# A change to a kernel

A Trainium2 kernel in raw Bass. Each change is traced through the code before it is run; then its result is given, and at the end why.

## The inputs

From the reference program:

~~~python
kernel_name = 'mk_seq_preln_d2_jaxref_r8_5be24e'
~~~

The reference program's inputs, by name, type and shape:

~~~text
L0_attn_hidden_states: float32 [4, 256, 512]
L0_attn_in_proj_w: float32 [18560, 512]
L0_attn_conv_w: float32 [10240, 1, 4]
L0_attn_conv_b: float32 [10240]
L0_attn_dt_bias: float32 [128]
L0_attn_A_log: float32 [128]
L0_attn_D: float32 [128]
L0_attn_norm_w: float32 [8192]
L0_attn_out_proj_w: float32 [512, 8192]
L0_ffn_c1_w: float32 [16, 512]
L0_ffn_c2_w: float32 [1792, 16]
L0_ffn_w1: float32 [1792, 512]
L0_ffn_w2t: float32 [1792, 512]
L1_attn_Wq_c: float32 [192, 512]
L1_attn_bq_c: float32 [192]
L1_attn_Wq_up: float32 [6144, 192]
L1_attn_bq_up: float32 [6144]
L1_attn_Wkv_c: float32 [128, 512]
L1_attn_bkv_c: float32 [128]
L1_attn_Wkv_up: float32 [8192, 64]
L1_attn_bkv_up: float32 [8192]
L1_attn_Wo: float32 [512, 128]
L1_attn_bo: float32 [512]
L1_ffn_weight: float32 [512, 512]
L1_ffn_bias: float32 [512]
L1_ffn_centroids: float32 [64, 512]
L1_ffn_assignments: int32 [512]
~~~

## The kernel

This version passes the check below. Parts that the changes do not touch are left out, as marked.

~~~python
from contextlib import ExitStack
import concourse.bass as bass
from concourse import mybir
ALU = mybir.AluOpType
ACT = mybir.ActivationFunctionType
F32 = mybir.dt.float32
BF16 = mybir.dt.bfloat16
F32R = mybir.dt.float32r
I32 = mybir.dt.int32
AX_X = mybir.AxisListType.X
P = 128
D = 512
KD = D // P
TOK = 1024
NB, SEQ = 4, 256
CH = 128
NU = TOK // CH
HALF = TOK // 2
# ... lines 19 to 25 left out
EPS = 1e-5
F1, SP1 = 1792, 32
FT1 = F1 // P
QF = F1 // 4
NF = 2 * FT1
RANK = 16
NH, QL, KVL, DN, DR, DV = 32, 192, 64, 128, 64, 128
# ... lines 33 to 38 stand in the diff
BCAT = 4
QUERY_AT = {2: (0, 2), 3: (0, 3), 4: (1, 0), 5: (1, 1), 7: (1, 2)}
QUERY_AT.update({2 * NB * i + v: (i + (v > 1), j) for i in range(1, NPAIR) for v, j in ((1, 3), (3, 0), (5, 1), (7, 2))
                 if i + (v > 1) < NPAIR})
WO_TO = ((A, C, E, T), (Y0, Y1, T, S))
class Link:
    def __init__(self, eng, sem):
        self.eng, self.sem, self.at, self.n = eng, sem, 0, 0
    def __call__(self, ins):
        self.n += 1
        ins.then_inc(self.sem, 1)
        self.eng.wait_ge(self.sem, self.at + self.n)
def bass_layers(nc, d, out):
    with ExitStack() as ctx:
# ... lines 53 to 56 left out
        PS = ctx.enter_context(nc.psum_tensor("PS", [P, 8, 512], F32))
        x = sb("x", [P, KD, TOK])
        sq = sb("sq", [P, KD, TOK])
        xnh = sb("xnh", [P, KD, TOK], F32R)
        xnl = sb("xnl", [P, KD, TOK], F32R)
# ... lines 62 to 68 left out
        identF, causal, onesD, ones = (cst[:, n * P:(n + 1) * P] for n in range(4))
# ... lines 70 to 115 left out
        r2.at = early
        dtv, dte, dtu, dtm, dtl, cum = (r2(TOK) for _ in range(6))
        logs = r2(TOK)
# ... lines 119 to 123 left out
        xn = r(KD, TOK)
        sdn = r(TOK)
        LNW = r.at
        r = Room()
        r.at = LNW
# ... lines 129 to 140 left out
        hs = r(2, HALF)
        r = Room()
        r.at = LNW
        w_qc = r(KD, QL)
        w_kvc = r(KD, P)
        projected = r.at
        bq = r(2)
        bkv = r(1)
        bv = r(NH)
        bvs = r(1)
# ... lines 151 to 158 stand in the diff
        qcB = r(TOK)
        kv = r(TOK)
        rounded_off = r.at
        osum = r(TOK)
        lasting = r.at
        kvT = r(NU, KVL)
        w_v = r(2, DV)
# ... lines 166 to 171 stand in the diff
        mxv = r(4, 2)
# ... lines 173 to 179 stand in the diff
        bd = r(KD)
        asg = r(D, dt=I32)
        iop = r(1)
        assert r.at <= projected
        r.at = chosen
        w_d = r(KD, D)
        asf = r(D)
        oneh = r(D)
        assert r.at <= rounded_off
        r.at = lasting
        lg = r(HALF)
        es = r(NU, NC)
        cmx = r(NU)
        csum = r(NU)
        hit = r(NU, NC)
        qsel = r(NU)
        diag = r(NU, P)
        csel = r(1)
        rsel = r(KD)
        qrow = r(TOK)
# ... lines 200 to 210 stand in the diff
        def query_bank(i, j):
            return C if i == 0 and j == 1 else A
        def half(h):
            return slice(h * HALF, (h + 1) * HALF)
        def col(n):
            return slice(n * P, (n + 1) * P)
        def chunk(h, c):
            return slice(h * HALF + c * P, h * HALF + (c + 1) * P)
        def in_chunks(v):
            return v.rearrange("p k (c t) -> p k c t", t=P)
        def wide_row(first, at):
            return PS[:, first:first + 4, at:at + P].unsqueeze(1).to_broadcast([P, KD, 4, P])
# ... lines 223 to 251 left out
        def _(sp):
# ... lines 253 to 258 left out
            for dst, name in ((prm, "prm"), (prm_bc, "prm_bc")):
                sp.dma_start(dst, d[name]).then_inc(s["prm_in"], 16)
            def w_load(order, block):
                sp.wait_ge(s["wlo"], order)
                sp.dma_start(w_raw, d["w_xg"][block]).then_inc(s["w_in"], 16)
            def wo_load(q):
                sp.wait_ge(s["wolo"], q)
                sp.dma_start(wo_raw, d["w_o"][q]).then_inc(s["wo_in"], 16)
# ... lines 267 to 269 left out
            sp.dma_start(wo_raw, d["w_o"][0]).then_inc(s["wo_in"], 16)
            w_load(1, 1)
            w_load(2, 2)
            sp.wait_ge(s["logs"], 1)
            sp.dma_start(decay, logs).then_inc(s["scr"], 16)
            sp.wait_ge(s["scr"], 16)
            rows(0, 0)
            rows(1, 1)
            def group(g, first=False, final=False):
                for i in range(TPG):
# ... lines 280 to 286 left out
                    sp.wait_ge(s["exps"], 3 * t + 3)
                    if t + 2 < NT:
                        rows(k, t + 2)
                    elif not k:
                        sp.dma_start(x[:, 0:2], d["x"][:, 0:2]).then_inc(s["rows0"], 16)
                    else:
                        for h in range(2):
                            sp.dma_start(x[:, 2:4, half(h)], d["x"][:, 2:4, half(h)]).then_inc(s[f"x_in{h}"], 16)
            groups(group)
            sp.wait_ge(s["c1_set"], 1)
            for n in range(4):
                sp.dma_start(c2[32 * n:32 * n + RANK], d["c2"]).then_inc(s["c2_in"], 16)
            for n in range(4):
# ... lines 300 to 327 stand in the diff
                    for dst, name in ((w_c, "w_c"), (w_d, "w_d"), (bd, "bd"), (asg[0:NC], "asg"), (iop, "iop")):
                        sp.dma_start(dst, d[name]).then_inc(s["d_in"], 16)
            for h, name in enumerate(("x4p", "x4")):
                for m in range(KD):
                    sp.wait_ge(s[name], m + 1)
                    sp.dma_start(out[:, m, half(h)], x[:, m, half(h)]).then_inc(s["out"], 16)
            sp.wait_ge(s["out"], 16 * 2 * KD)
        @block.gpsimd
        def _(po):
            freed_first(po, "pool")
            nc.gpsimd.memset(sumsq, 0.0).then_inc(s["ssz"], 1)
            po.wait_ge(s["ssz"], 1)
            po.wait_ge(s["ln_var"], 2)
            nc.gpsimd.memset(sq[:, :, :], 0.0).then_inc(s["sq_set"], 1)
            def low(order):
                po.wait_ge(s["whi"], order + 1)
                k = (order + 1) % 2
                nc.gpsimd.tensor_tensor(wl[:, k], w_raw, wh[:, k].bitcast(F32), ALU.subtract).then_inc(s["wlo"], 1)
            def from_end(t, k):
                po.wait_ge(s[f"rows{k}"], 16 * (t // 2) + 16)
                end = rowB[:, 2 * k:2 * k + 2].rearrange("p h (b t) -> p b t h", t=SEQ)[:, :, CH - 1]
                nc.gpsimd.tensor_tensor(fromend[:, k], end, aT[:, 0::2, 2 * t:2 * t + 2], ALU.subtract).then_inc(s["fromend"], 1)
            def squares(t):
                po.wait_ge(s["sqd"], t + 2)
                po.wait_ge(s["ssq"], t + 1)
                nc.gpsimd.tensor_tensor(sumsq, sumsq, ysq, ALU.add).then_inc(s["ssq"], 1)
            def z_low(t, k):
                po.wait_ge(s["zhi"], t + 1)
                nc.gpsimd.tensor_tensor(zl[:, k], zt[:, k], zh[:, k].bitcast(F32), ALU.subtract).then_inc(s["zlo"], 1)
            def wo_low(q, low=wol[:, :, :], high=woh[:, :, :]):
                po.wait_ge(s["wohi"], q + 1)
# ... lines 359 to 379 left out
            po.wait_ge(s["ln_l"], 2)
            nc.gpsimd.memset(dtm, 1.0).then_inc(s["dt_set"], 1)
            low(1)
            low(2)
            po.wait_ge(s["dt_sb"], 3)
            groups(group)
            for n in range(2 * KD):
                h, m = divmod(n, KD)
                if n == 0:
                    po.wait_ge(s["rows0"], 16 * (NT // 2) + 16)
                if m == 0:
                    po.wait_ge(s[f"x_in{h}"], 32)
                po.wait_ge(s["ol_m"], n + 1)
                nc.gpsimd.tensor_tensor(x[:, m, half(h)], x[:, m, half(h)], sq[:, m, half(h)], ALU.add).then_inc(s["x1"], 1)
            nc.gpsimd.memset(c2, 0.0)
            nc.gpsimd.memset(c1, 0.0).then_inc(s["c1_set"], 1)
            po.wait_ge(s["c2_in"], 16 * 4)
            nc.gpsimd.tensor_copy(c2r, c2).then_inc(s["c2_r"], 1)
            po.wait_ge(s["c2_r"], 1)
            R = slice(HP, P)
            nc.gpsimd.tensor_tensor(c2r[R], c2[R], c2r[R].bitcast(F32), ALU.subtract).then_inc(s["c2_r"], 1)
            for h in range(2):
                po.wait_ge(s["ln_h"], h + 3)
                nc.gpsimd.tensor_tensor(xnl[:, :, half(h)], xn[:, :, half(h)], xnh[:, :, half(h)].bitcast(F32), ALU.subtract)\
                    .then_inc(s["ln_l"], 1)
            def rest(n, part, high, low):
                k, c = n % 2, slice(part * KD * P, (part + 1) * KD * P)
                po.wait_ge(s[high], n + 1)
                nc.gpsimd.tensor_tensor(wl[:, k, c], w_f[:, k, c], wh[:, k, c].bitcast(F32), ALU.subtract)\
                    .then_inc(s[low], 1)
# ... lines 410 to 419 stand in the diff
        @block.tensor
        def _(pe):
            mm = nc.tensor.matmul
            def narrow(bank, at, ones_of, v, h):
                for k in range(v.shape[1]):
                    for c in range(4):
                        last = mm(PS[32 * c:32 * c + 32, bank, at:at + P], ones_of[:, 0:32], v[:, k, chunk(h, c)],
                                  start=(k == 0), stop=(k == v.shape[1] - 1))
                return last
            def widen(first, at, v):
                for c in range(4):
                    R = slice(32 * c, 32 * c + 1)
                    last = mm(PS[:, first + c, at:at + P], ones[R], v[R], start=True, stop=True)
                return last
            def widen_pair(j, v):
                for q in range(2):
                    c = 2 * q + j
                    R = slice(32 * c, 32 * c + 1)
# ... lines 438 to 472 left out
            def split(bank, terms):
                for n, (ah, al, bh, bl) in enumerate(terms):
                    mm(PS[:, bank], ah, bh, start=(n == 0), stop=False)
                    mm(PS[:, bank], ah, bl, start=False, stop=False)
                    last = mm(PS[:, bank], al, bh, start=False, stop=(n == len(terms) - 1))
                return last
# ... lines 479 to 687 left out
            def down(n):
                k, at = n % 2, n % FT1
# ... lines 690 to 710 left out
            for n in range(NF):
                if n + 1 < NF:
                    hidden(n + 1)
                if n == 0:
                    pe.wait_ge(s["mT"], 2 * NU)
# ... lines 716 to 718 left out
                if n == FT1 + 3:
                    pe.wait_ge(s["ln_m"], 5)
                    widen_pair(0, sdn[:, col(0)]).then_inc(s["rows_w"], 1)
                if n == FT1 + 4:
                    pe.wait_ge(s["rows_w"], 2)
                    widen_pair(1, sdn[:, col(0)]).then_inc(s["ln_mw"], 1)
# ... lines 725 to 727 left out
                if n == FT1 + 9:
                    pe.wait_ge(s["ln_rc"], 5)
                    widen_pair(0, sdn[:, col(2)]).then_inc(s["rows_w"], 1)
                if n == FT1 + 10:
                    pe.wait_ge(s["rows_w"], 3)
                    widen_pair(1, sdn[:, col(2)]).then_inc(s["ln_rw"], 1)
                down(n)
            def latent_A(h, bank):
# ... lines 736 to 742 stand in the diff
            def keys_turned():
# ... lines 744 to 770 stand in the diff
                pe.wait_ge(s["ql"], 4 * i + b // 2 * 2 + hh + 1)
                if w >= 2:
                    pe.wait_ge(s["p_e"], w - 1)
                elif w == 0:
                    pe.wait_ge(s["qc_l"], 3)
                    pe.wait_ge(s["ql"], 2)
                if w == 2 * NB // 2:
                    pe.wait_ge(s["qc_l"], 6)
                for q in range(2):
                    to, c, keys = PS[:, C + w % 2, q * SEQ:(q + 1) * SEQ], col(2 * b + q), slice(b * SEQ, (b + 1) * SEQ)
                    mm(to, qh[i % 2][:, hh, c], kvh[:, keys], start=True, stop=False)
                    mm(to, qh[i % 2][:, hh, c], kvl[:, keys], start=False, stop=False)
                    last = mm(to, ql[i % 2][:, hh, c], kvh[:, keys], start=False, stop=True)
                last.then_inc(s["s_ps"], 1)
            def turn_p(w):
                pe.wait_ge(s["p_n"], w + 1)
# ... lines 787 to 793 stand in the diff
                                                   pr[:, w % 4, q, col(kt)], identF)
                last.then_inc(s["pT_ps"], 1)
            def values(g, i, v):
# ... lines 797 to 818 stand in the diff
                    pe.wait_ge(s["x3"], KD)
                else:
                    pe.wait_ge(s["pT"], NV - 1)
# ... lines 822 to 828 stand in the diff
            mean(2, 1)
            mean_wide(2, 1)
            fold(1)
            latent_B(0, C)
            spread(2, 1)
            latent_kv(0, E)
            spread_wide(2, 1)
# ... lines 836 to 863 stand in the diff
                    pe.wait_ge(s["dn_b"], n - 1)
                project(KD + m if h else C + m % 2, w_d[:, :, col(m)], h).then_inc(s["dn_ps"], 1)
            def logits(h):
                for k in range(KD):
                    for q in range(2):
                        tokens = slice(h * HALF + q * SEQ, h * HALF + (q + 1) * SEQ)
                        last = mm(PS[q * NC:(q + 1) * NC, A, h * SEQ:(h + 1) * SEQ], w_c[:, k], xn[:, k, tokens],
# ... lines 871 to 919 left out
        def _(ac):
# ... lines 921 to 944 left out
            def high(order):
# ... lines 946 to 948 left out
            def fall_of(t, k, hh):
# ... lines 950 to 953 left out
                for u in range(NU):
                    last = act(PS[:, LB + u // 4, col(u % 4)], rowB[:, 2 * k + hh, col(u)], ACT.Relu, scale=-1.0,
                               bias=aT[:, u, 2 * t + hh:2 * t + hh + 1])
# ... lines 957 to 959 left out
            def exp_of(t, k):
                ac.wait_ge(s["fromend"], t + 1)
                ac.wait_ge(s["used"], 3 * t + 3)
                for b in range(NB):
                    for hh in range(2):
                        last = act(PS[:, LB + b // 2, col(2 * hh + b % 2)], rowB[:, 2 * k + hh, col(2 * b + 1)], ACT.Exp,
                                   bias=fromend[:, k, b, hh:hh + 1])
# ... lines 967 to 994 left out
            def group(g, first=False, final=False):
                for i in range(TPG):
# ... lines 997 to 1044 left out
                    if i in (BCAT - 1, BCAT) and not final:
                        ac.wait_ge(s["g_ps"], t + 2)
                        high(x_order(g, i + 1, final) if side == 0 else bc_order(g))
# ... lines 1048 to 1050 left out
                    if k:
                        if not (first and i < 2):
                            ac.wait_ge(s["o_ps"], 2 * t - 2)
                        z_high(t - 1, 0)
                        wo_high(PPG * g + i // 2)
            high(0)
            ac.wait_ge(s["first_in"], 16 * 2)
# ... lines 1058 to 1065 stand in the diff
            for m in range(2):
                c_bc(0, m)
            for q in range(2):
                ac.wait_ge(s["dt_T"], q + 1)
                act(dtT[:, 4 * q:4 * q + 4], PS[:, YB + q].rearrange("p (u h) -> p u h", u=4), ACT.Copy).then_inc(s["dt_sb"], 1)
            high(2)
            th_bc(0, 0)
            ac.wait_ge(s["dt_T"], 3)
            act(aT.rearrange("p (q u) h -> p q (u h)", q=2), pair_of(YB), ACT.Copy).then_inc(s["dt_sb"], 1)
# ... lines 1075 to 1086 left out
            def last_high(h):
                ac.wait_ge(s["o_ps"], 2 * NT - 4)
                ac.wait_ge(s["zd"], NT + h)
                act(zh[:, 1, half(h)], zt[:, 1, half(h)], ACT.Copy).then_inc(s["zhi"], 1)
            def last_root(h):
                ac.wait_ge(s["f0_ps"], h + 1)
                act(sd[:, col(h)], PS[:, LB + h, col(2)], ACT.Sqrt, bias=epsc, scale=1.0 / INTER0).then_inc(s["f0_sd"], 1)
            def t1_high(h, bank):
                ac.wait_ge(s["c1_ps"], h + 1)
                act(t1h[:, half(h)], PS[:, bank], ACT.Copy).then_inc(s["t1h"], 1)
# ... lines 1097 to 1115 left out
            def mask_part(v):
                u, q = divmod(v, 2)
                ac.wait_ge(s["first_ps"], v + 1)
                act(maskT[:, q * FT1 // 2:(q + 1) * FT1 // 2, col(u)],
                    PS[:, Y0:Y0 + 2].rearrange("p q (c t) -> p (q c) t", t=P)[:, 0:FT1 // 2], ACT.Relu).then_inc(s["mT"], 1)
            def rounded(n, part, done):
# ... lines 1122 to 1125 left out
                act(wh[:, k, c], w_f[:, k, c], ACT.Copy).then_inc(s["fw2h" if part else "fw1h"], 1)
            for v in range(2 * NU):
# ... lines 1128 to 1132 left out
                if v in (4, 8):
                    h = v // 4 - 1
                    ac.wait_ge(s["ln_xn"], h + 3)
                    act(xnh[:, :, half(h)], xn[:, :, half(h)], ACT.Copy).then_inc(s["ln_h"], 1)
# ... lines 1137 to 1140 left out
            for n in range(NF):
# ... lines 1142 to 1146 left out
                act(zh[:, n % 2, 0:HALF], hs[:, n % 2], ACT.Copy).then_inc(s["hs_h"], 1)
# ... lines 1148 to 1152 left out
                    square(2, 0)
                if n == FT1 + 7:
                    root(2, 0, T, 2 * P)
            def latent_A(h, bank):
                ac.wait_ge(s["qc_ps"], 3 * h + 1)
                act(qcA[:, half(h)], PS[:, bank], ACT.Identity, bias=bq[:, 0:1]).then_inc(s["qc"], 1)
# ... lines 1159 to 1170 stand in the diff
                ac.wait_ge(s["qc"], 3 * h + 3)
                act(kvh[:, half(h)], kv[:, half(h)], ACT.Copy).then_inc(s["qc_h"], 1)
# ... lines 1173 to 1186 stand in the diff
                    ac.wait_ge(s["pT_ps"], w - 3)
                for q in range(2):
                    last = act(pr[:, w % 4, q], PS[:, C + w % 2, q * SEQ:(q + 1) * SEQ], ACT.Exp,
                               bias=nmx[:, w % 4, q:q + 1], scale=float(DN + DR) ** -0.5,
                               accum_out=rs[:, w % 4, q:q + 1])
                last.then_inc(s["p_e"], 1)
            def copy(w):
                ac.wait_ge(s["pT_ps"], w + 1)
                if w >= 4:
                    ac.wait_ge(s["pv_ps"], w // 2 - 1)
                act(pT[:, w % 4], PS[:, T + w % 2].rearrange("p (a b) -> p a b", a=2), ACT.Copy).then_inc(s["pT"], 1)
# ... lines 1198 to 1207 stand in the diff
            fold(1)
            square(2, 1)
            latent_B(0, C)
            root(2, 1, Y0)
# ... lines 1212 to 1237 stand in the diff
            def dense(m):
                ac.wait_ge(s["dn_ps"], m + 1)
                act(dn[:, m, half(0)], PS[:, C + m % 2], ACT.Identity, bias=bd[:, m:m + 1]).then_inc(s["dn_b"], 1)
            act(sdn[:, HALF:HALF + 1], epsc, ACT.Sqrt)
            mean(3, 0, A)
            square(3, 0)
            root(3, 0, A)
            mean(3, 1, Y0)
# ... lines 1246 to 1257 left out
        def _(ve):
            V = nc.vector
            freed_first(ve, "dve")
            tt, ts, stt = V.tensor_tensor, V.tensor_scalar, V.scalar_tensor_tensor
# ... lines 1262 to 1268 left out
            def inverse(n, h, sd=sdn):
                ve.wait_ge(s["ln_sd"], 2 * n + h + 1)
                V.reciprocal(sd[:, col(2 + h)], sd[:, col(2 + h)]).then_inc(s["ln_rc"], 1)
# ... lines 1272 to 1283 left out
            V.memset(ones, 1.0).then_inc(s["dt_set"], 1)
# ... lines 1285 to 1289 left out
            V.tensor_copy(wh[:, 0, w0], w_dt).then_inc(s["dt_set"], 1)
            ve.wait_ge(s["dt_set"], 2)
            tt(wl[:, 0, w0], w_dt, wh[:, 0, w0].bitcast(F32), ALU.subtract).then_inc(s["dt_set"], 1)
# ... lines 1293 to 1298 left out
            ts(prm[:, :, 0:5], prm[:, :, 0:5], 0.5, None, ALU.mult)
            ts(prm[:, :, 6:7], prm[:, :, 6:7], 0.5, None, ALU.mult)
            ts(prm_bc[:, :, 0:5], prm_bc[:, :, 0:5], 0.5, None, ALU.mult).then_inc(s["prm"], 1)
            ve.wait_ge(s["dt_A"], 1)
            less = hv[:, 3:4]
            link(ts(less, hv[:, 2:3], -1.0, None, ALU.mult))
            for h in range(2):
                ve.wait_ge(s["dt_ps"], h + 1)
                ts(dtv[:, half(h)], PS[:, LB + h], hv[:, 0:1], None, ALU.add).then_inc(s["dt_v"], 1)
# ... lines 1308 to 1318 stand in the diff
            for u in range(NU):
                last = V.tensor_tensor_scan(cum[:, col(u)], dtm[:, col(u)], dtv[:, col(u)], 0.0, ALU.mult, ALU.add)
            link(last)
            ts(logs, cum, less, None, ALU.mult).then_inc(s["logs"], 1)
            def quarters(v):
                return v.rearrange("p (q b t) -> p q b t", q=2, t=SEQ)
            def tap(a, bank, w, k, done, order):
# ... lines 1326 to 1328 left out
                ins = stt(o, pair_of(bank).rearrange("p q (b t) -> p q b t", t=SEQ)[:, :, :, :SEQ - k], w[:, 3 - k:4 - k], o,
                          ALU.mult, ALU.add)
                ins.then_inc(s["tap"] if k < 3 else done, 1)
            def gate(n, k):
                ve.wait_ge(s["th_g"], n + 1)
                stt(both(sg[:, k]), both(sg[:, k]), 1.0, pair_of(GB if n else YB), ALU.add, ALU.mult).then_inc(s["sgd"], 1)
            def silu_x(n, k):
                ve.wait_ge(s["th_x"], n + 1)
                stt(xs[:, k], thx, 1.0, xs[:, k], ALU.add, ALU.mult).then_inc(s["xs"], 1)
# ... lines 1338 to 1341 left out
            def silu_bc(g, m):
                ve.wait_ge(s["th_bc"], 2 * g + m + 1)
                stt((Bs, Cs)[m], (thx if g == 0 and m == 0 else thc), 1.0, (Bs, Cs)[m], ALU.add, ALU.mult).then_inc(s["bcs"], 1)
            def turned(t):
                ve.wait_ge(s["T_ps"], t + 1)
                tt(xdt.rearrange("p u (h c) -> p u h c", h=2), pair_of(YB).rearrange("p q (u h c) -> p (q u) h c", u=4, h=2),
                   across(dtT[:, :, bass.ds(2 * t, 2)].unsqueeze(3), (P, NU, 2, HP)), ALU.mult).then_inc(s["xdt"], 1)
            def weigh(t, hh):
                ve.wait_ge(s["exps"], 3 * t + hh + 1)
                by = GT[:, t // TPG % 2]
                if hh < 2:
                    tt(both(ring[:, hh]), pair_of(LB), both(by[:, 0:TOK]), ALU.mult).then_inc(s["used"], 1)
# ... lines 1354 to 1450 left out
            def last_sum(n):
# ... lines 1452 to 1459 left out
                tt(o, o, PS[:, LB:LB + 4, col(h)], ALU.mult).then_inc(s["ol_m"], 1)
            def t1_sum(h, bank):
# ... lines 1462 to 1464 left out
                stt(t1[:, half(h)], t1h[:, half(h)].bitcast(F32), low_rows, PS[:, bank], ALU.mult, ALU.add).then_inc(s["t1"], 1)
# ... lines 1466 to 1478 left out
            for b in range(4):
                R = slice(32 * b, 32 * b + SP1)
# ... lines 1481 to 1487 left out
            for v in range(2 * NU):
# ... lines 1489 to 1492 left out
                if v == 3:
                    t1_sum(1, Y0)
                ve.wait_ge(s["in_ps"], v + 1)
                scores = PS[:, 2 * q:2 * q + 2, 0:QF].rearrange("p b (g i) -> p b g i", i=SP1)
                top = mx[:, q].rearrange("p (b g) -> p b g", b=2)
                V.tensor_reduce(top, scores, AX_X, ALU.max).then_inc(s["mx"], 1)
                ve.wait_ge(s["mx"], v + 1)
                if v >= 2:
# ... lines 1501 to 1508 stand in the diff
                if n >= 2:
                    ve.wait_ge(s["hs_l"], n - 1)
                stt(hs[:, k], PS[:, A + k], 0.0, maskT[:, n % FT1, half(h)], ALU.max, ALU.mult).then_inc(s["hs"], 1)
                ve.wait_ge(s["hs_h"], n + 1)
                tt(zl[:, k, 0:HALF], hs[:, k], zh[:, k, 0:HALF].bitcast(F32), ALU.subtract).then_inc(s["hs_l"], 1)
                if n % FT1 == FT1 - 1:
                    ve.wait_ge(s["f_out"], n + 1)
                    tt(x[:, :, half(h)], x[:, :, half(h)], PS[:, C:C + KD], ALU.add).then_inc(s["x2"], 1)
                if n == FT1 + 4:
                    ve.wait_ge(s["ln_mw"], 5)
                    tt(in_pairs(xn[:, :, half(0)]), in_pairs(x[:, :, half(0)]), paired_row(), ALU.subtract).then_inc(s["ln_xc"], 1)
                if n == FT1 + 8:
                    inverse(2, 0)
                if n == FT1 + 11:
                    ve.wait_ge(s["ln_rw"], 5)
# ... lines 1524 to 1538 stand in the diff
                ts(nmx[:, w % 4], mxv[:, w % 4], -float(DN + DR) ** -0.5, None, ALU.mult).then_inc(s["nmx"], 1)
            def norm(w):
                ve.wait_ge(s["p_e"], w + 1)
                la(V.reciprocal(rinv[:, w % 4], rs[:, w % 4]))
                tt(pr[:, w % 4], pr[:, w % 4], across(rinv[:, w % 4].unsqueeze(2), (P, 2, SEQ)), ALU.mult)\
                    .then_inc(s["p_n"], 1)
            link(V.reduce_sum(bvs, bv, AX_X))
            latent_low(0, 0)
            center(2, 1)
            latent_low(1, 0)
            inverse(2, 1)
            scaled(2, 1)
# ... lines 1551 to 1561 stand in the diff
                    latent_low(1, 1)
                    latent_low(2, 1)
                if w - 1 in QUERY_AT:
                    query(*QUERY_AT[w - 1])
            def value_sum(h):
                ve.wait_ge(s["wv_ps"], 2 * NPAIR - 1 + h)
                ts(osum[:, half(h)], PS[:, Y0 + h], bvs, None, ALU.add).then_inc(s["bvs"], 1)
            def residual(h):
                for m in range(KD):
                    ve.wait_ge(s["wo_ps"], KD * h + m + 1)
                    o = x[:, m, half(h)]
                    stt(o, PS[:, WO_TO[h][m]], bo[:, m:m + 1], o, ALU.add, ALU.add).then_inc(s["x3"], 1)
# ... lines 1574 to 1576 left out
            ts(oneh[0:NC], asf[0:NC], iop[0:NC], None, ALU.is_equal).then_inc(s["csel"], 1)
# ... lines 1578 to 1589 left out
            tt(es, logits, across(cmx.unsqueeze(2), (P, NU, NC)), ALU.subtract).then_inc(s["ct_mx"], 1)
# ... lines 1591 to 1598 left out
            ts(csel[0:NC], PS[0:NC, A, 0:1], 0.0, None, ALU.is_gt).then_inc(s["csel"], 1)
# ... lines 1600 to 1613 left out
def layout(np, v):
# ... lines 1615 to 1648 left out
    L["w_qc"] = ptile(f("L1_attn_Wq_c").T)
    L["w_kvc"] = ptile(f("L1_attn_Wkv_c").T)
    bq = np.zeros((P, 2), np.float32)
# ... lines 1652 to 1671 left out
def kernel(**inputs):
# ... lines 1673 to 1679 left out
    d["scr"] = nc.dram_tensor("scr", [3, H0, TOK], BF16).ap()
# ... lines 1681 to 1685 left out
~~~

## The check

Each version is built for the chip and then run in the instruction-level simulator with its race detector on. The run must end, and the outputs must be finite and agree with the reference within bounds. A version can fail by a data race, a semaphore race, a deadlock, NaN or inf, wrong values, a read of memory that it has not written, or a refusal by the build. The simulator fills memory that was never written with NaN and refuses most reads of bytes that still belong to an earlier tile. The race detector takes semaphore waits and drains, with what follows from them, as order. Queue order serves between TensorE's matmuls and transposes, except in the row-tile case below; on another engine it does not order a compute instruction's write after an earlier compute instruction's read, whatever the distance. It also counts as data races, when nothing orders them, two engines on one PSUM bank and 32-partition quadrant, reads included; two matmuls from different row tiles of one tiling mode into one bank and quadrant; and two Pool instructions in which different Q7 cores both read or both write the same 16 partitions, the cores being counted from each operand's start partition. A wait on an engine's compute instruction covers its earlier compute instructions. Most reads of SBUF or PSUM bytes last written under another tensor's name are refused, padding included.

## Change 1, to the kernel above

~~~diff
--- before.py
+++ after.py
@@ -33,6 +33,7 @@
 NPAIR = NH // 2
 NV = 2 * NB * NPAIR
 QROWS = QL - P + 1
+QB = QL - P
 NC = 64
 A, B, C, E, Y0, Y1, T, S = range(8)
 XB, GB, LB, YB = 0, 2, 4, 6
@@ -151,8 +152,11 @@
         bo = r(KD)
         w_oT = r(D)
         HW = QL + 1 + KVL
-        w_h = r(2, 2, HW)
+        w_h = r(2, 2, HW + QB)
         lAB = r(2, 4, P)
+        biasT = r(NH)
+        bqB = r(2)
+        bias_rows = sdn[0:NH, HALF + KVL:HALF + 2 * KVL]
         assert r.at <= chosen
         r.at = chosen
         qcA = r(TOK)
@@ -166,6 +170,8 @@
         qcAh, qcBh, kvh = (xnh[:, n] for n in range(3))
         qcAl, qcBl, kvl = (xnl[:, n] for n in range(3))
         lABh, lABl = (v.rearrange("p a (n c) -> p a n c", n=4) for v in (woh, wol))
+        wvh, wvl = lABl[:, :, 1], lABl[:, :, 3]
+        oTh, oTl = xnh[:, 3], xnl[:, 3]
         qh, ql = (zh, wh), (zl, wl)
         pr = r(4, 2, SEQ)
         nmx = r(4, 2)
@@ -173,7 +179,6 @@
         rs = r(4, 2)
         rinv = r(4, 2)
         pT = r(4, 2, SEQ)
-        oT = r(2, TOK)
         r = Room()
         r.at = LNW
         w_c = r(KD, NC)
@@ -200,11 +205,11 @@
         dn = r(KD, TOK)
         s = {n: sem("s_" + n) for n in (
             "cst_in x_in0 x_in1 first_in prm_in x1 ln_h ln_l w_in whi wlo wo_in wohi wolo zhi zlo x2 x3 x4 x4p ln_mean ln_m ln_mw ln_rc ln_rw ln_xc ln_sq ln_var ln_sd ln_xn link "
-            "dt_ps dt_v dt_set dt_abs dt_e dt_u dt_ln dt_A dt_dt dt_T logs scr rows0 rows1 sq_set "
+            "dt_ps dt_v dt_set dt_abs dt_e dt_A dt_dt dt_T logs scr rows0 rows1 sq_set "
             "bc_ps x_ps g_ps T_ps fromend Y_ps G_ps o_ps c_x c_bc th_x th_bc th_g fall exps "
             "sqd ssz ssq conv_x conv_bc xs bcs sgd xdt used yv zd z_last gtm oacc prm f0_ps f0_sd f0_rc rows_w ol_ps ol_x ol_m tap dt_sb "
             "f_in c2_in c1_set c2_r c1_ps t1h t1 in_ps mx eq eqT_ps eqT first_ps mT w_f0 w_f1 h_ps hs hs_h hs_l fw1h fw1l fw2h fw2l f_out "
-            "a_in qc_ps qc kvT_ps kvT qc_h qc_l w_h0 w_h1 w_v0 w_v1 lab cb_ps cb cb_h cb_l q_ps qp ql s_ps nmx p_e p_n pT_ps pT pv_ps oT wv_ps bvs wo_ps "
+            "a_in qc_ps qc qc_h qc_l w_h0 w_h1 w_v0 w_v1 qb qb_ps cb_ps cb cb_h cb_l q_ps qp ql s_ps nmx p_e p_n pT_ps pT pv_ps oT oT_l wvh wvl wv_ps bvs wo_ps "
             "d_in ct_ps ct_sb ct_t ct_mx ct_e hit cnt_ps csel rs_ps qs_ps dn_ps dn_b dn_m out".split())}
         def fold_step(i):
             return 2 if i else 4
@@ -300,28 +305,34 @@
                 sp.dma_start(c1[:, :, 32 * n:32 * n + RANK], d["c1"]).then_inc(s["f_in"], 16)
             def heads_load(i):
                 k = i % 2
-                sp.dma_start(w_h[:, k], d["w_h"][i][:, :, 0:HW]).then_inc(s[f"w_h{k}"], 16)
+                sp.dma_start(w_h[:, k, :, 0:QL], d["w_h"][i][:, :, 0:QL]).then_inc(s[f"w_h{k}"], 16)
+                sp.dma_start(w_h[:, k, :, QL:], d["w_h"][i][:, :, P:HW]).then_inc(s[f"w_h{k}"], 16)
                 sp.dma_start(lAB[:, k, 0::2, KVL:], d["w_h"][i][:, :, HW:]).then_inc(s[f"w_h{k}"], 16)
-                sp.dma_start(lAB[0:QROWS, k, 1::2, KVL:], d["w_hB"][i]).then_inc(s[f"w_h{k}"], 16)
+                for n in range(2):
+                    sp.dma_start(lAB[n * QB:(n + 1) * QB, k, 1::2, KVL:], d["w_hB"][i][0:QB]).then_inc(s[f"w_h{k}"], 16)
             for n in range(NF):
                 if n >= 2:
                     sp.wait_ge(s["fw2l"], n - 1)
                 sp.dma_start(w_f[:, n % 2], d["w_f"][n % FT1]).then_inc(s[f"w_f{n % 2}"], 16)
                 if n == 5:
-                    sp.wait_ge(s["lab"], 1)
+                    sp.wait_ge(s["mT"], 2 * NU)
                     for dst, name in ((w_qc, "w_qc"), (w_kvc, "w_kvc"), (bq, "bq"), (bkv, "bkv"), (bv, "bv"), (bo, "bo"), (w_oT, "w_oT")):
                         sp.dma_start(dst, d[name]).then_inc(s["a_in"], 16)
+                    for n in range(2):
+                        sp.dma_start(bqB[n * QB:(n + 1) * QB], d["bq"][0:QB]).then_inc(s["a_in"], 16)
+                        sp.dma_start(bias_rows[n * NPAIR:(n + 1) * NPAIR], d["w_hB"][:, QB, n]).then_inc(s["a_in"], 16)
                 if n in (6, 7):
                     heads_load(n - 6)
             sp.wait_ge(s["x2"], 2)
             for i in range(NPAIR + 1):
                 k = i % 2
                 if 2 <= i < NPAIR:
-                    sp.wait_ge(s["cb_l"], i - 1)
+                    sp.wait_ge(s["cb_l"], 2 * i - 2)
+                    sp.wait_ge(s["qb"], i - 1)
                     heads_load(i)
                 if i:
                     if i > 2:
-                        sp.wait_ge(s["wv_ps"], 2 * i - 4)
+                        sp.wait_ge(s["wvl"], i - 2)
                     sp.dma_start(w_v[:, 1 - k], d["w_v"][i - 1]).then_inc(s[f"w_v{1 - k}"], 16)
                 if i == 2:
                     sp.wait_ge(s["qc_l"], 6)
@@ -410,10 +421,25 @@
             for n in range(NF):
                 rest(n, 0, "fw1h", "fw1l")
                 rest(n, 1, "fw2h", "fw2l")
+            def values_low(i):
+                k = i % 2
+                po.wait_ge(s["wvh"], i + 1)
+                nc.gpsimd.tensor_tensor(wvl[:, k], w_v[:, k], wvh[:, k].bitcast(F32), ALU.subtract).then_inc(s["wvl"], 1)
             for i in range(NPAIR):
                 po.wait_ge(s["cb_h"], i + 1)
-                nc.gpsimd.tensor_tensor(lABl[:, i % 2], lAB[:, i % 2], lABh[:, i % 2].bitcast(F32), ALU.subtract)\
+                if i:
+                    po.wait_ge(s["cb_l"], 2 * i)
+                if i >= 2:
+                    values_low(i - 2)
+                k, R = i % 2, slice(QB, P)
+                nc.gpsimd.tensor_tensor(lABl[:, k, 0::2], lAB[:, k, 0::2], lABh[:, k, 0::2].bitcast(F32), ALU.subtract)\
                     .then_inc(s["cb_l"], 1)
+                po.wait_ge(s["cb_l"], 2 * i + 1)
+                nc.gpsimd.tensor_tensor(lABh[R, k, 1::2], lAB[R, k, 1::2], lABh[R, k, 1::2].bitcast(F32), ALU.subtract)\
+                    .then_inc(s["cb_l"], 1)
+            po.wait_ge(s["cb_l"], 2 * NPAIR)
+            for i in range(NPAIR - 2, NPAIR):
+                values_low(i)
             for m in range(KD):
                 po.wait_ge(s["dn_m"], m + 1)
                 nc.gpsimd.tensor_tensor(x[:, m, half(0)], x[:, m, half(0)], dn[:, m, half(0)], ALU.add).then_inc(s["x4p"], 1)
@@ -736,7 +762,8 @@
                 project(bank, w_qc[:, :, 0:P], h).then_inc(s["qc_ps"], 1)
             def latent_B(h, bank):
                 for k in range(KD):
-                    last = mm(PS[0:QL - P, bank], w_qc[:, k, P:QL], xn[:, k, half(h)], start=(k == 0), stop=(k == KD - 1))
+                    for n in range(2):
+                        last = mm(PS[n * QB:(n + 1) * QB, bank], w_qc[:, k, P:QL], xn[:, k, half(h)], start=(k == 0), stop=(k == KD - 1))
                 last.then_inc(s["qc_ps"], 1)
             def latent_kv(h, bank):
                 project(bank, w_kvc, h).then_inc(s["qc_ps"], 1)
@@ -744,27 +771,42 @@
                 pe.wait_ge(s["qc"], 6)
                 for u in range(NU):
                     last = nc.tensor.transpose(PS[:, S, u * KVL:(u + 1) * KVL], kv[0:KVL, col(u)], identF[0:KVL, 0:KVL])
-                last.then_inc(s["kvT_ps"], 1)
+                last.then_inc(s["qc_ps"], 1)
             def fold(i):
                 if i:
                     pe.wait_ge(s["cb"], i)
-                pe.wait_ge(s[f"w_h{i % 2}"], 48 * (i // 2) + 48)
+                    pe.wait_ge(s["qb"], i)
+                pe.wait_ge(s[f"w_h{i % 2}"], 80 * (i // 2) + 80)
                 w = w_h[:, i % 2]
                 for n in range(4):
-                    last = mm(PS[:, B, SEQ + n * KVL:SEQ + (n + 1) * KVL], w[:, n // 2, col(n % 2)], w[:, n // 2, QL + 1:HW],
+                    last = mm(PS[:, B, SEQ + n * KVL:SEQ + (n + 1) * KVL], w[:, n // 2, col(n % 2)], w[:, n // 2, 2 * P + 1:],
                               start=True, stop=True)
+                if i < 2:
+                    fold_bias(i, 0)
+                if i == 0:
+                    pe.wait_ge(s["a_in"], 16 * 11)
+                    mm(PS[KVL:, B, KVL:KVL + NH], bias_rows, identF[0:NH, 0:NH], start=True, stop=True).then_inc(s["qb_ps"], 1)
                 last.then_inc(s["cb_ps"], 1)
+            def fold_bias(i, at):
+                w = w_h[:, i % 2]
+                for hh in range(2):
+                    last = mm(PS[0:KVL, B, at + hh:at + hh + 1], w[:, hh, 2 * P + 1:], w[:, hh, 2 * P:2 * P + 1], start=True, stop=True)
+                last.then_inc(s["qb_ps"], 1)
             def query(i, j):
                 h, hh = divmod(j, 2)
-                pe.wait_ge(s["cb_l"], i + 1)
+                pe.wait_ge(s["cb_l"], 2 * i + 2)
                 if i or j > 1:
                     pe.wait_ge(s["ql"], 4 * i + j)
-                R = slice(0, QROWS)
+                R = slice(0, QB)
                 a, b, k = 2 * hh, 2 * hh + 1, i % 2
+                to = PS[:, query_bank(i, j)]
                 if i == 0:
                     pe.wait_ge(s["qc_l"], 3 * h + 2)
-                split(query_bank(i, j), [(lABh[:, k, a], lABl[:, k, a], qcAh[:, half(h)], qcAl[:, half(h)]),
-                          (lABh[R, k, b], lABl[R, k, b], qcBh[R, half(h)], qcBl[R, half(h)])]).then_inc(s["q_ps"], 1)
+                mm(to, lABh[:, k, a], qcAh[:, half(h)], start=True, stop=False)
+                mm(to, lABh[:, k, a], qcAl[:, half(h)], start=False, stop=False)
+                mm(to, lABl[:, k, a], qcAh[:, half(h)], start=False, stop=False)
+                mm(to, lABh[:, k, b], qcBh[:, half(h)], start=False, stop=False)
+                mm(to, lABh[R, k, b], qcBl[R, half(h)], start=False, stop=True).then_inc(s["q_ps"], 1)
             def scores(w):
                 i, v = divmod(w, 2 * NB)
                 b, hh = divmod(v, 2)
@@ -787,7 +829,7 @@
                 if w >= 2:
                     pe.wait_ge(s["pT"], w - 1)
                 elif w == 1:
-                    pe.wait_ge(s["kvT"], 1)
+                    pe.wait_ge(s["qc"], 7)
                 for kt in range(2):
                     for q in range(2):
                         last = nc.tensor.transpose(PS[:, T + w % 2, kt * SEQ + q * P:kt * SEQ + (q + 1) * P],
@@ -797,22 +839,28 @@
                 b = g % NB
                 if g:
                     pe.wait_ge(s["oT"], g)
+                    pe.wait_ge(s["oT_l"], g)
                 if v == fold_step(i) and i + 2 < NPAIR:
                     fold(i + 2)
+                elif v == fold_step(i) + 2 and i + 2 < NPAIR:
+                    pe.wait_ge(s["cb"], i + 3)
+                    fold_bias(i + 2, SEQ)
                 else:
                     pe.wait_ge(s["cb"], min(i + 3, NPAIR) if v > 2 else min(i + 2, NPAIR))
                 pe.wait_ge(s["pT"], 2 * g + 2)
-                pe.wait_ge(s["kvT"], 1)
+                pe.wait_ge(s["qc"], 7)
                 for kt in range(2):
                     for hh in range(2):
                         last = mm(PS[hh * KVL:(hh + 1) * KVL, B, 0:SEQ], kvT[:, 2 * b + kt], pT[:, (2 * g + hh) % 4, kt],
                                   start=(kt == 0), stop=(kt == 1))
                 last.then_inc(s["pv_ps"], 1)
             def sum_up(i, h):
-                pe.wait_ge(s[f"w_v{i % 2}"], 16 * (i // 2) + 16)
-                pe.wait_ge(s["oT"], NB * i + 2 * h + 2)
-                mm(PS[:, Y0 + h], w_v[:, i % 2], oT[:, i % 2, half(h)], start=(i == 0), stop=(i == NPAIR - 1))\
-                    .then_inc(s["wv_ps"], 1)
+                k = i % 2
+                pe.wait_ge(s["wvl"], i + 1)
+                pe.wait_ge(s["oT_l"], NB * i + 2 * h + 2)
+                mm(PS[:, Y0 + h], wvh[:, k], oTh[:, half(h)], start=(i == 0), stop=False)
+                mm(PS[:, Y0 + h], wvl[:, k], oTh[:, half(h)], start=False, stop=False)
+                mm(PS[:, Y0 + h], wvh[:, k], oTl[:, half(h)], start=False, stop=(i == NPAIR - 1)).then_inc(s["wv_ps"], 1)
             def project_out(h):
                 pe.wait_ge(s["bvs"], h + 1)
                 if h:
@@ -822,7 +870,7 @@
                 for m in range(KD):
                     mm(PS[:, WO_TO[h][m]], w_oT[:, col(m)], osum[:, half(h)], start=True, stop=True).then_inc(s["wo_ps"], 1)
             fold(0)
-            pe.wait_ge(s["a_in"], 16 * 7)
+            pe.wait_ge(s["a_in"], 16 * 11)
             pe.wait_ge(s["ln_xn"], 5)
             latent_A(0, A)
             pe.wait_ge(s["x2"], 2)
@@ -836,28 +884,32 @@
             pe.wait_ge(s["qc"], 2)
             query(0, 0)
             query(0, 1)
-            for w in range(NV + 5):
+            for w in range(0, NV + 6, 2):
                 i, v = divmod(w, 2 * NB)
                 if w < NV:
                     scores(w)
                 if w == 0:
                     pe.wait_ge(s["ln_xn"], 6)
                     latent_A(1, Y0)
-                if w == 1:
+                if w < NV:
+                    scores(w + 1)
+                if w == 0:
                     latent_B(1, Y1)
                     latent_kv(1, S)
                 if w == 2:
                     keys_turned()
-                if 2 <= w < NV + 2:
-                    turn_p(w - 2)
-                if w % 2 == 0 and 4 <= w < NV + 4:
+                if 4 <= w < NV + 4:
                     values(w // 2 - 2, i, v)
                 if w == NV + 2:
                     project_out(0)
                 if v in (0, 4) and w >= 2 * NB:
                     sum_up(i - 1, v // 4)
-                if w in QUERY_AT:
-                    query(*QUERY_AT[w])
+                for u in (w, w + 1):
+                    if 2 <= u < NV + 2:
+                        turn_p(u - 2)
+                for u in (w, w + 1):
+                    if u in QUERY_AT:
+                        query(*QUERY_AT[u])
             def dense(m, h):
                 n = KD * h + m
                 if n in (2, 3):
@@ -1058,8 +1110,8 @@
             act(hv[:, 2:3], hv[:, 1:2], ACT.Exp).then_inc(s["dt_A"], 1)
             ac.wait_ge(s["dt_abs"], 1)
             act(dte, dte, ACT.Exp).then_inc(s["dt_e"], 1)
-            ac.wait_ge(s["dt_u"], 1)
-            act(dtl, dtu, ACT.Ln).then_inc(s["dt_ln"], 1)
+            ac.wait_ge(s["dt_abs"], 2)
+            act(dtl, dtu, ACT.Ln).then_inc(s["dt_e"], 1)
             act(hv[:, 4:5], hv[:, 1:2], ACT.Tanh)
             high(1)
             ac.wait_ge(s["prm"], 1)
@@ -1159,12 +1211,10 @@
                 ac.wait_ge(s["qc"], 3 * h + 1)
                 act(qcAh[:, half(h)], qcA[:, half(h)], ACT.Copy).then_inc(s["qc_h"], 1)
             def latent_B(h, bank):
-                R = slice(0, QROWS)
                 ac.wait_ge(s["qc_ps"], 3 * h + 2)
-                act(qcB[0:QL - P, half(h)], PS[0:QL - P, bank], ACT.Identity, bias=bq[0:QL - P, 1:2]).then_inc(s["qc"], 1)
+                act(qcB[:, half(h)], PS[:, bank], ACT.Identity, bias=bqB[:, 1:2]).then_inc(s["qc"], 1)
                 ac.wait_ge(s["qc"], 3 * h + 2)
-                ac.wait_ge(s["lab"], 2)
-                act(qcBh[R, half(h)], qcB[R, half(h)], ACT.Copy).then_inc(s["qc_h"], 1)
+                act(qcBh[:, half(h)], qcB[:, half(h)], ACT.Copy).then_inc(s["qc_h"], 1)
             def latent_kv(h, bank):
                 ac.wait_ge(s["qc_ps"], 3 * h + 3)
                 act(kv[:, half(h)], PS[:, bank], ACT.Identity, bias=bkv).then_inc(s["qc"], 1)
@@ -1173,14 +1223,31 @@
             def fold(i):
                 k = i % 2
                 ac.wait_ge(s["cb_ps"], i + 1)
+                if i < 2:
+                    ac.wait_ge(s["qb_ps"], i + 2)
                 act(lAB[:, k, :, 0:KVL], PS[:, B, SEQ:].rearrange("p (n c) -> p n c", n=4), ACT.Copy).then_inc(s["cb"], 1)
                 ac.wait_ge(s["cb"], i + 1)
-                ac.wait_ge(s[f"w_h{k}"], 48 * (i // 2) + 48)
+                ac.wait_ge(s[f"w_h{k}"], 80 * (i // 2) + 80)
                 act(lABh[:, k], lAB[:, k], ACT.Copy).then_inc(s["cb_h"], 1)
+                if i < 2:
+                    fold_bias(i, 0)
+            def fold_bias(i, at):
+                ac.wait_ge(s["qb_ps"], i + 2)
+                if i == 0:
+                    act(biasT[KVL:], PS[KVL:, B, KVL:KVL + NH], ACT.Copy)
+                act(biasT[0:KVL, i::NPAIR], PS[0:KVL, B, at:at + 2], ACT.Copy).then_inc(s["qb"], 1)
+            def values_high(i):
+                k = i % 2
+                ac.wait_ge(s[f"w_v{k}"], 16 * (i // 2) + 16)
+                if i >= 2:
+                    ac.wait_ge(s["wv_ps"], 2 * i - 2)
+                act(wvh[:, k], w_v[:, k], ACT.Copy).then_inc(s["wvh"], 1)
             def query(i, j):
                 h, hh = divmod(j, 2)
                 ac.wait_ge(s["q_ps"], 4 * i + j + 1)
-                act(qh[i % 2][:, hh, half(h)], PS[:, query_bank(i, j)], ACT.Copy).then_inc(s["qp"], 1)
+                ac.wait_ge(s["qb"], i + 1)
+                act(qh[i % 2][:, hh, half(h)], PS[:, query_bank(i, j)], ACT.Identity, bias=biasT[:, hh * NPAIR + i:hh * NPAIR + i + 1])\
+                    .then_inc(s["qp"], 1)
             def exp(w):
                 ac.wait_ge(s["nmx"], w + 1)
                 if w >= 4:
@@ -1198,10 +1265,10 @@
             def value(g):
                 i, b = divmod(g, NB)
                 ac.wait_ge(s["pv_ps"], g + 1)
-                if i >= 2:
-                    ac.wait_ge(s["wv_ps"], 2 * i - 4 + b // 2 + 1)
-                act(oT[:, i % 2, b * SEQ:(b + 1) * SEQ], PS[:, B, 0:SEQ], ACT.Copy).then_inc(s["oT"], 1)
-            ac.wait_ge(s["a_in"], 16 * 7)
+                if i:
+                    ac.wait_ge(s["wv_ps"], 2 * i - 2 + b // 2 + 1)
+                act(oTh[:, b * SEQ:(b + 1) * SEQ], PS[:, B, 0:SEQ], ACT.Copy).then_inc(s["oT"], 1)
+            ac.wait_ge(s["a_in"], 16 * 11)
             fold(0)
             latent_A(0, A)
             mean(2, 1, Y0)
@@ -1212,26 +1279,35 @@
             latent_kv(0, E)
             query(0, 0)
             query(0, 1)
-            for w in range(NV + 5):
+            for w in range(0, NV + 6, 2):
                 i, v = divmod(w, 2 * NB)
-                if 2 <= w < NV + 2:
-                    copy(w - 2)
                 if w < NV:
                     exp(w)
                 if w == 0:
                     latent_A(1, Y0)
-                if w == 1:
+                if w == 2:
+                    ac.wait_ge(s["qc_ps"], 7)
+                    act(kvT, PS[:, S].rearrange("p (u c) -> p u c", u=NU), ACT.Copy).then_inc(s["qc"], 1)
+                if 4 <= w < NV + 4:
+                    value(w // 2 - 2)
+                if v == fold_step(i) and i + 2 < NPAIR:
+                    fold(i + 2)
+                elif v == fold_step(i) + 2 and i + 2 < NPAIR:
+                    fold_bias(i + 2, SEQ)
+                if v == 6 and i < NPAIR:
+                    values_high(i)
+                if 2 <= w < NV + 2:
+                    copy(w - 2)
+                if w < NV:
+                    exp(w + 1)
+                if w == 0:
                     latent_B(1, Y1)
                     latent_kv(1, S)
-                if w == 2:
-                    ac.wait_ge(s["kvT_ps"], 1)
-                    act(kvT, PS[:, S].rearrange("p (u c) -> p u c", u=NU), ACT.Copy).then_inc(s["kvT"], 1)
-                if w % 2 == 0 and 4 <= w < NV + 4:
-                    value(w // 2 - 2)
-                if w in QUERY_AT:
-                    query(*QUERY_AT[w])
-                if v == fold_step(i) and i + 2 < NPAIR:
-                    fold(i + 2)
+                if 2 <= w < NV + 2:
+                    copy(w - 1)
+                for u in (w, w + 1):
+                    if u in QUERY_AT:
+                        query(*QUERY_AT[u])
             def logits(h):
                 ac.wait_ge(s["ct_ps"], h + 1)
                 act(lg[:, h * SEQ:(h + 1) * SEQ], PS[:, A, h * SEQ:(h + 1) * SEQ], ACT.Copy).then_inc(s["ct_sb"], 1)
@@ -1308,11 +1384,11 @@
             ve.wait_ge(s["dt_v"], 2)
             stt(dte, dtv, -1.0, dtv, ALU.mult, ALU.min).then_inc(s["dt_abs"], 1)
             ve.wait_ge(s["dt_e"], 1)
-            ts(dtu, dte, 1.0, None, ALU.add).then_inc(s["dt_u"], 1)
-            ve.wait_ge(s["dt_u"], 1)
+            ts(dtu, dte, 1.0, None, ALU.add).then_inc(s["dt_abs"], 1)
+            ve.wait_ge(s["dt_abs"], 2)
             link(stt(cum, dtu, -1.0, dte, ALU.add, ALU.subtract))
             link(stt(dtv, dtv, 0.0, cum, ALU.max, ALU.subtract))
-            ve.wait_ge(s["dt_ln"], 1)
+            ve.wait_ge(s["dt_e"], 2)
             tt(dtv, dtv, dtl, ALU.add).then_inc(s["dt_dt"], 1)
             ve.wait_ge(s["dt_dt"], 1)
             ve.wait_ge(s["dt_set"], 4)
@@ -1501,8 +1577,6 @@
                     ve.wait_ge(s["eqT_ps"], v - 1)
                 tt(eq[:, q].rearrange("p (b g i) -> p b g i", b=2, i=SP1), scores, across(top.unsqueeze(3), shape),
                    ALU.is_equal).then_inc(s["eq"], 1)
-            ve.wait_ge(s["mT"], 2 * NU)
-            V.memset(lAB, 0.0).then_inc(s["lab"], 1)
             for n in range(NF):
                 k, h = n % 2, n // FT1
                 ve.wait_ge(s["h_ps"], n + 1)
@@ -1524,15 +1598,22 @@
                     tt(in_pairs(xn[:, :, half(0)]), in_pairs(xn[:, :, half(0)]), paired_row(), ALU.mult).then_inc(s["ln_xn"], 1)
             ve.wait_ge(s["x2"], 2)
             def latent_low(n, h):
-                dst, src, high = ((qcAl, qcA, qcAh), (qcBl[0:QROWS], qcB[0:QROWS], qcBh[0:QROWS]), (kvl, kv, kvh))[n]
+                dst, src, high = ((qcAl, qcA, qcAh), (qcBl[0:QB], qcB[0:QB], qcBh[0:QB]), (kvl, kv, kvh))[n]
                 ve.wait_ge(s["qc_h"], 3 * h + n + 1)
                 tt(dst[:, half(h)], src[:, half(h)], high[:, half(h)].bitcast(F32), ALU.subtract).then_inc(s["qc_l"], 1)
-            V.memset(qcB[QL - P:QROWS], 1.0).then_inc(s["lab"], 1)
             la = link
             def query(i, j):
                 h, hh = divmod(j, 2)
                 ve.wait_ge(s["qp"], 4 * i + j + 1)
-                tt(ql[i % 2][:, hh, half(h)], PS[:, query_bank(i, j)], qh[i % 2][:, hh, half(h)].bitcast(F32), ALU.subtract).then_inc(s["ql"], 1)
+                stt(ql[i % 2][:, hh, half(h)], PS[:, query_bank(i, j)], biasT[:, hh * NPAIR + i:hh * NPAIR + i + 1],
+                    qh[i % 2][:, hh, half(h)].bitcast(F32), ALU.add, ALU.subtract).then_inc(s["ql"], 1)
+            def value_low(g):
+                i, b = divmod(g, NB)
+                to = slice(b * SEQ, (b + 1) * SEQ)
+                ve.wait_ge(s["oT"], g + 1)
+                if i:
+                    ve.wait_ge(s["wv_ps"], 2 * i - 2 + b // 2 + 1)
+                tt(oTl[:, to], PS[:, B, 0:SEQ], oTh[:, to].bitcast(F32), ALU.subtract).then_inc(s["oT_l"], 1)
             def top(w):
                 ve.wait_ge(s["s_ps"], w + 1)
                 la(V.tensor_reduce(mxv[:, w % 4], PS[:, C + w % 2].rearrange("p (q t) -> p q t", q=2), AX_X, ALU.max))
@@ -1551,11 +1632,13 @@
             latent_low(2, 0)
             query(0, 0)
             query(0, 1)
-            for w in range(NV + 1):
+            for w in range(NV + 5):
                 if w < NV:
                     top(w)
-                if w:
+                if 0 < w <= NV:
                     norm(w - 1)
+                if w >= 5 and w % 2:
+                    value_low((w - 5) // 2)
                 if w == 1:
                     latent_low(0, 1)
                 if w == 2:
~~~

### Trace

1. The hunks, in order.
- `QB = 64`; `w_h` rows grow from HW = 257 to 321; new `biasT`, `bqB`; `bias_rows` is a view of `sdn[0:32, 576:640]`.
- `wvh`, `wvl` are slots 1 and 3 of `lABl` (in `wol`); `oTh`, `oTl` are `xnh[:, 3]`, `xnl[:, 3]`; `oT` goes.
- Semaphores: `dt_u`, `dt_ln`, `kvT_ps`, `kvT`, `lab` go; `qb`, `qb_ps`, `oT_l`, `wvh`, `wvl` come.
- SP: five DMAs per `heads_load`, four more on `a_in`, new waits.
- Pool: `values_low`; two subtracts per pair on `cb_l`.
- PE: doubled `latent_B`, `fold_bias`, new `query`, `values`, `sum_up`; the loop steps by 2.
- ACT: `fold_bias`, `values_high`, biased `query`, reordered loop.
- DVE: merged dt semaphores, both `lab` memsets gone, `value_low`.

2. Semaphore count: five removed, five added.

3. DMA counts. `heads_load` issues 2 + 1 + 2 = 5 DMAs, 80 per call, matching `80 * (i // 2) + 80`. `a_in` gets 7 + 4 = 11, matching `16 * 11`. `w_h[..., QL:]` is 321 − 192 = 129 wide and the source `P:HW` is 129. Columns 128:256 hold source 128:192 twice, column 256 the bias, 257:321 the last 64. `col(1)` therefore yields 128 partitions, all written.

4. PE `fold`. In `fold(0)` the comprehension-free loop leaves `last` on the fourth matmul into `PS[:, B, 256:512]`. `fold_bias(0, 0)` has its own local `last` and increments `qb_ps` to 1; the `bias_rows` matmul takes it to 2. `last.then_inc(s["cb_ps"], 1)` attaches to the fourth matmul, which precedes those bias matmuls. Can ACT read bank B while they still write? ACT `fold` adds `ac.wait_ge(s["qb_ps"], i + 2)` for i < 2: 2 for pair 0, 3 for pair 1. For i ≥ 2, `fold_bias(i, SEQ)` raises `qb_ps` to i + 2, the value ACT waits for. Closed.

5. The `bias_rows` matmul: stationary [32, 64], moving [32, 32], output partitions 64:128, columns 64:96. It is a 32-row tile at row 0 following 128-row matmuls, a different tiling mode, so the row-tile rule does not apply between them. Is `sdn[0:32, 576:640]` disturbed? The printed uses are `col(0)`, `col(2)`, `col(2 + h)` and, later, column 512. The DMA is behind `mT` ≥ 16; the layer-norm bodies are left out.

6. PE `fold(1)` writes bank B after `cb` ≥ 1 and `qb` ≥ 1; `qb` is incremented by the last ACT read in `fold_bias(0, 0)`, which covers the earlier one. Ordered.

7. `fold_step`: 4 for i = 0, 2 otherwise. Bank B in steady state, i = 1. At w = 10 (v = 2), `values(3)` waits `oT` ≥ 3 and `oT_l` ≥ 3, runs `fold(3)` (waits `cb` ≥ 3, `qb` ≥ 3), then the pv matmuls. ACT runs `value(3)` after `pv_ps` ≥ 4, which covers all PE writes, and increments `oT` to 4. ACT then runs `fold(3)`, reading `PS[:, B, SEQ:]` on all partitions.

8. DVE `value_low(3)` runs at w = 11: `ve.wait_ge(s["oT"], g + 1)` is 4, then `tt(oTl[:, to], PS[:, B, 0:SEQ], ...)` reads bank B on all partitions. Is it ordered against ACT's `fold(3)` read? ACT's read waits only on `cb_ps` ≥ 4, already met, and never on `oT_l`. On DVE, the waits before `value_low(3)`, in order:
- `top(11)` waits `s_ps` ≥ 12. PE `scores(11)` waited `p_e` ≥ 10, that is `exp(9)`, which precedes `value(3)` on ACT.
- `norm(10)` waits `p_e` ≥ 11, `exp(10)`, also before `value(3)`.
- `wv_ps` applies only for g ≥ 4.
- `oT` ≥ 4 is the instruction immediately before `fold(3)`'s read.

Nothing after ACT's `fold` read reaches DVE first. DVE's read is released by the `value(3)` completion, and ACT's read comes right behind `value(3)` in ACT's own queue. The Trainium skill, PSUM — Partial Sum Buffer, states that a ScalarE read and a VectorE read in one bank and quadrant collide even at disjoint columns, and the check counts this as a race.

9. First occurrence, i = 0. At w = 4, ACT: `exp(4)`, `value(0)` (`oT` = 1), then v == 4 gives `fold(2)`, reading `PS[:, B, 256:512]`. DVE at w = 5: `top(5)`, `norm(4)` (`p_e` ≥ 5, `exp(4)`), `value_low(0)` with `oT` ≥ 1 and i = 0. DVE's `query` calls before it, at w = 3 and 4, wait `qp` from ACT's w = 2 trip; the one for key 4 stands after `value_low` in the w = 5 trip. `s_ps` ≥ 6 comes from `scores(5)`, issued before `values(0)` on PE. No order exists in either direction. The same happens at w = 6: ACT `value(1)`, then `fold_bias(2, SEQ)` reads `PS[0:64, B, 256:258]`, beside DVE `value_low(1)` at w = 7. The passing version had no DVE read of bank B in this loop, so the pairing is new.

10. Is w = 4 reached without a deadlock? PE at w = 0: `scores(0)`, `latent_A(1)`, `scores(1)`, latents. ACT: `exp(0)`, `latent_A`, `exp(1)`, `latent_B`, `latent_kv`, bringing `qc` to 6. DVE: `top(0)`, `top(1)`, `norm(0)`, `latent_low(0, 1)`. At w = 2 PE runs `scores(2)`, `scores(3)`, `keys_turned` (`qc_ps` 7), `turn_p(0)`, `turn_p(1)` (`qc` ≥ 7). ACT runs `exp(2)`, the `kvT` copy, `copy(0)`. `turn_p(0)` needs `p_n` 1 and `turn_p(1)` needs `p_n` 2, both given by DVE. `query(0, 2)` needs `qc_l` ≥ 5 from DVE w = 2, given after `norm(1)`. At w = 4 `scores(4)` needs `ql` ≥ 3, `qc_l` ≥ 6: DVE w = 3 ends with `query(0, 2)`. `fold(2)` needs `w_h0` ≥ 160; SP loads after `x2` 2, `cb_l` ≥ 2, `qb` ≥ 1, all early. Progress holds.

11. Earlier candidates. With the `lAB` memset gone, slots 1 and 3 are filled on 128 partitions by two DMAs and the ACT copy, so no unwritten bytes are read. `qcB` is written on all partitions; `qcBl` is written and read on 0:64. The SP wait on `mT` ≥ 16 replaces the wait the memset carried. Pool's second subtract uses partitions 64:128 on all three operands, after `cb_l` ≥ 2i + 1; it writes `lABh` from a float32 view in place. `query` mixes a 64-row matmul at row 0 with full ones, no second row tile. The merged `dt_abs` and `dt_e` counts are chained: 1, `dt_e` 1, 2, `dt_e` 2. `heads_load(2)` overwrites `w_h[:, 0]` after `qb` ≥ 1, covering `fold_bias`.

12. Later places. `cb_l` ends at 32; `wvh` waits `wv_ps` ≥ 2i − 2 for slot reuse; `value` waits `wv_ps` for the single `oTh`. The new `stt` has one PSUM tensor input. SBUF growth is about 290 floats inside a room whose bound is left out.

13. Weighing. The build is expected to accept the kernel, and no earlier fault shows in the printed lines. The first fault is the unordered pair on bank B at w = 4/5: ACT's `fold(2)` read against DVE's `value_low(0)` read, with no semaphore between them on any schedule. The forecast is a data race of the PSUM-bank kind.

Verdict before the run: it fails with a data race (chance of passing: 6 in 100).

### Result

The version failed with a data race.

~~~text
PsumBankConflict: PSUM bank conflict (core 0): DVE READ(PS) and the earlier Activation READ(PS) both use PSUM bank 1, partitions 0-31, and nothing orders them: the earlier instruction is Activation instruction #2311 and engine DVE is only synchronized with Activation instructions through #2310.
Prior Instruction I-18085 : ACT Activation wait:S[s_cb_ps]>=3 out=[dt.float32@arena_set+8236:[[25960, 128], [128, 4], [1, 64]]] in=[dt.float32@PS_set+768:[[4096, 128], [1, 256]], 0, 1, 0] func=ActivationFunctionType.Copy  update:S[s_cb]++1
Current Instruction I-21944 : DVE TensorTensor wait:S[s_oT]>=1 out=[dt.float32r@xnl_set+3072:[[4096, 128], [1, 256]]] in=[dt.float32@PS_set+512:[[4096, 128], [1, 256]], dt.float32@xnh_set+3072:[[4096, 128], [1, 256]]] op=AluOpType.subtract  update:S[s_oT_l]++1
~~~

## Trying a fix

Steps 8 and 9 found it: DVE `value_low(0)`, released by `s_oT` >= 1, meets ACT `fold(2)`, which waits `s_cb_ps` >= 3, on bank 1. DVE must also await `cb`, and `qb` for the `fold_bias` twin, from the same ACT trip.

~~~diff
--- before.py
+++ after.py
@@ -1611,5 +1611,8 @@
                 i, b = divmod(g, NB)
                 to = slice(b * SEQ, (b + 1) * SEQ)
+                n, v = divmod(2 * g + 4, 2 * NB)
                 ve.wait_ge(s["oT"], g + 1)
+                if n + 2 < NPAIR and v in (fold_step(n), fold_step(n) + 2):
+                    ve.wait_ge(s["cb" if v == fold_step(n) else "qb"], n + 3)
                 if i:
                     ve.wait_ge(s["wv_ps"], 2 * i - 2 + b // 2 + 1)
~~~

ACT runs `value(g)` in trip 2g + 4, so the new waits fall exactly where `fold(n + 2)` or `fold_bias(n + 2, SEQ)` follows it; those raise `cb` or `qb` to n + 3. PE issues their matmuls before the value matmuls, so the waits need nothing from the blocked DVE. PE's next write waits `oT_l`. The remaining risk is a hidden fault in left-out lines, such as `sdn` reuse or the room's bound, or a later value error. Chance of passing: 75 in 100.

The patched version passed the check.

The run confirms that the two added DVE waits order the bank `B` readers in the simulator; the patched version was not run on a chip. It cures the fault and keeps the whole change. `value_low` gives up its overlap only with the `fold` or `fold_bias` of its own trip. The `qb` half answers a pair that no message reported, and no run tested it alone. The doubts about left-out lines brought no failure here.

## Why change 1 failed

The rule comes from the message and from the Trainium skill, PSUM — Partial Sum Buffer: two engines on one bank and quadrant collide, two reads at disjoint columns included. By that page colliding readers mostly get wrong data, so on a chip a run in which the two reads overlap in time could go wrong too (not run). Before the change, the printed DVE loop did not read bank `B`, so ACT's `fold` read needed no order against that loop.

The trace in hindsight. Steps 8 and 9 decided it: step 8 listed DVE's waits before `value_low`, and step 9 named the reported pair. The further pair in step 9, `fold_bias(2, SEQ)` against `value_low(1)`, was not reported; the patched version orders it through `qb`. Step 5 rested on left-out layer-norm bodies and step 12 on a left-out space bound. The patched version differs from the failing one only in `value_low`, so both doubts, and the candidates of step 11, are closed for the simulator only.

To carry over. When a change adds a second engine reading a PSUM bank, released by a semaphore from the first reader, check what the first engine issues right after that increment: any further access to the same bank and quadrant, even a read of other columns, is unordered unless another wait orders it.
